# A change to a kernel

A Trainium2 kernel in Tile for eight cores. Each change is traced through the code before it is run; then its result is given, and at the end why.

## The inputs

From the reference program:

~~~python
kernel_name = 'mk_early_fusion_d1_tok_img1024_r4_e53ca8'
~~~

The reference program's inputs, by name, type and shape, before any split over the cores:

~~~text
x: bfloat16 [16, 3, 96, 96]
txt: bfloat16 [16, 32, 256]
L0_tok_cls_token: bfloat16 [1, 1, 256]
L0_tok_cls_pos_embedding: bfloat16 [1, 1, 256]
L0_tok_ln1_g: bfloat16 [768]
L0_tok_ln1_b: bfloat16 [768]
L0_tok_W: bfloat16 [768, 256]
L0_tok_bias: bfloat16 [256]
L0_tok_ln2_g: bfloat16 [256]
L0_tok_ln2_b: bfloat16 [256]
L0_attn_wq: bfloat16 [256, 256]
L0_attn_wk: bfloat16 [256, 256]
L0_attn_wv: bfloat16 [256, 256]
L0_attn_wo: bfloat16 [256, 256]
L0_ffn_gate_w: bfloat16 [8, 256]
L0_ffn_beta: bfloat16 [8]
L0_ffn_gate_proj_w: bfloat16 [8, 256, 512]
L0_ffn_up_proj_w: bfloat16 [8, 256, 512]
L0_ffn_down_proj_w: bfloat16 [8, 512, 256]
L0_ffn_shared_gate_w: bfloat16 [1, 256, 512]
L0_ffn_shared_up_w: bfloat16 [1, 256, 512]
L0_ffn_shared_down_w: bfloat16 [1, 512, 256]
~~~

## The kernel

This version passes the check below.

~~~python
import numpy as np
import concourse.bass as bass
import concourse.tile as tile
from concourse import mybir
from concourse.kernels.custom_comms.operand import DstId, remote_transfer
from concourse.libnrt import PhysicalAddress, get_dma_mask_from_physical, logical_to_physical_core_id
ACT = mybir.ActivationFunctionType
ALU = mybir.AluOpType
AX = mybir.AxisListType
BF = mybir.dt.bfloat16
F32 = mybir.dt.float32
FH = mybir.dt.float16
T = 69
NP = 36
EPS = 1e-5
def input_shard_spec():
    eight = ("core_a", "core_b", "hbm")
    return {"x": (eight, None, None, None), "txt": (eight, None, None)}
def _tables():
    bf = mybir.dt.np(BF)
    def pack(items, rows):
        cols, parts, pos = {}, [], 0
        for name, arr in items:
            full = np.zeros((rows, arr.shape[1]), np.float32)
            full[: arr.shape[0]] = arr
            cols[name] = (pos, arr.shape[1])
            parts.append(full)
            pos += arr.shape[1]
        return np.concatenate(parts, 1), cols
    eye = np.eye(128, dtype=np.float32)
    rot = np.zeros((128, 128), np.float32)
    for i in range(0, 128, 2):
        rot[i + 1, i] = -1.0
        rot[i, i + 1] = 1.0
    m8 = np.zeros((128, 8), np.float32)
    for h in range(8):
        m8[16 * h : 16 * h + 16, h] = 1
    rep = np.zeros((16, 2, 3, 112), np.float32)
    for s_ in range(2):
        for c in range(3):
            for p in range(16):
                rep[p, s_, c, 64 * s_ + 16 * c + p] = 1
    ca, cola = pack([("M8", m8), ("IR", np.concatenate([eye, rot], 1))], 128)
    selh = np.zeros((2, 76, T), np.float32)
    for b in range(2):
        selh[b, 67, 0:NP] = 1
        selh[b, 64, NP] = selh[b, 65, NP] = 1
        for i in range(32):
            selh[b, 32 * b + i, 37 + i] = 1
    selg = np.zeros((76, 100), np.float32)
    selg[66] = 1
    selt = np.zeros((76, 8), np.float32)
    for i in range(8):
        selt[68 + i, i] = 1
    seqpos = np.concatenate([np.arange(1, 37), [0], np.arange(37, 69)])
    mq = np.where(seqpos[None, :] > seqpos[:, None], -1e30, 0.0).astype(np.float32)
    mk = np.ascontiguousarray(mq.T)
    omega = 1.0 / 10000.0 ** (np.arange(64, dtype=np.float64) / 63)
    y, x = np.meshgrid(np.arange(6), np.arange(6), indexing="ij")
    y = y.reshape(-1)[:, None] * omega[None]
    x = x.reshape(-1)[:, None] * omega[None]
    pe = np.concatenate([np.sin(x), np.cos(x), np.sin(y), np.cos(y)], 1).astype(np.float32)
    pet = np.zeros((T, 256), np.float32)
    pet[:NP] = pe
    cb, colb = pack(
        [("SELH0", selh[0]), ("SELH1", selh[1]), ("SELG", selg), ("SELT", selt), ("MQ", mq), ("MK", mk)], 76)
    freqs = 1.0 / 10000.0 ** (np.arange(0, 16, 2, dtype=np.float64) / 16)
    ang = seqpos[:, None] * freqs[None, :]
    cos = np.repeat(np.cos(ang), 2, axis=1).T
    sin = np.repeat(np.sin(ang), 2, axis=1).T
    cs = np.stack([np.tile(cos, (8, 1)), np.tile(sin, (8, 1))], 1)
    cs = np.concatenate([cs.reshape(128, -1), eye[:, :T]], 1)
    return rep.reshape(16, -1).astype(bf), ca.astype(bf), cola, cb.astype(bf), colb, cs.astype(np.float32), pet
def _to_rank0(arm, buf, src, sem):
    rank = arm.logical % 8
    node = arm.node_id_4 & 1
    first = (arm.logical - rank) % 128
    here = logical_to_physical_core_id(first + rank, node, trn_type="TRN2")
    there = logical_to_physical_core_id(first, node, trn_type="TRN2")
    pa = PhysicalAddress.from_phys(there)
    return remote_transfer(
        dst_ids=[DstId(rid=pa.rid, pnc=pa.pnc)],
        dma_engine_mask=get_dma_mask_from_physical(here, there),
        remote_sem=sem,
        src=src,
        dst=buf[:, rank],
    )
def _arrivals(arm):
    node = arm.node_id_4 & 1
    phys = [logical_to_physical_core_id(i, node, trn_type="TRN2") for i in range(8)]
    return sum(get_dma_mask_from_physical(p, phys[0]).bit_count() for p in phys[1:])
def kernel(tc, ins, outs):
    nc = tc.nc
    rep, ca, cola, cb_, colb, cs, pet = _tables()
    rdram = nc.inline_tensor(rep, name="ktab_r")
    adram = nc.inline_tensor(ca, name="ktab_a")
    bdram = nc.inline_tensor(cb_, name="ktab_b")
    fdram = nc.inline_tensor(cs, name="ktab_f")
    pdram = nc.inline_tensor(pet, name="ktab_p")
    mm = nc.tensor.matmul
    V_, A_, G_ = nc.vector, nc.scalar, nc.gpsimd
    def bc(ap, shape):
        return ap.broadcast_to(shape)
    with tc.sbuf_pool(name="sb", bufs=1) as sb:
        def S(shape, name, dt=BF):
            return sb.tile(shape, dt, name=name)
        X = S([112, 2, 36, 16], "X")
        Wt = S([112, 8, 256], "Wt")
        gb1 = S([16, 2, 48], "gb1")
        R = S([16, 2, 3, 112], "R")
        A = S([128, ca.shape[1]], "A")
        B = S([76, cb_.shape[1]], "B")
        CSt = S([128, 3, T], "CSt", F32)
        tt = S([76, 256], "tt")
        brow = S([1, 256], "brow")
        betab = S([T, 8], "betab")
        dum = S([128, 512], "dum")
        ones = S([128, 1], "ones")
        V_.memset(X[32:64], 0.0)
        V_.memset(dum[:], 0.0)
        V_.memset(ones[:], 1.0)
        V_.memset(Wt[32:64], 0.0)
        pe0 = S([T, 256], "pe0", F32)
        def load_x(eng, b, c):
            eng.dma_start(
                out=X[16 * c : 16 * c + 16, b].rearrange("p (g w) j -> p g (w j)", w=6),
                in_=ins["x"][b, c].rearrange("(h p) w -> p h w", p=16),
            )
        Wsrc = ins["L0_tok_W"][:, :].rearrange("(p s q c) d -> s c p q d", p=16, s=2, q=8, c=3)
        def load_w(eng, s, c):
            eng.dma_start(out=Wt[64 * s + 16 * c : 64 * s + 16 * c + 16], in_=Wsrc[s, c])
        nc.scalar.preload_act_table_set("natural_log_exp_and_others")
        nc.gpsimd.dma_start(out=R[:].rearrange("p s c d -> p (s c d)"), in_=rdram[:, :])
        nc.gpsimd.dma_start(out=gb1[:, 0], in_=ins["L0_tok_ln1_g"][:].rearrange("(p f) -> p f", p=16))
        nc.gpsimd.dma_start(out=gb1[:, 1], in_=ins["L0_tok_ln1_b"][:].rearrange("(p f) -> p f", p=16))
        load_x(nc.gpsimd, 0, 2)
        load_x(nc.gpsimd, 1, 2)
        load_x(nc.sync, 0, 0)
        load_x(nc.scalar, 0, 1)
        load_x(nc.sync, 1, 0)
        load_x(nc.scalar, 1, 1)
        load_w(nc.sync, 0, 0)
        load_w(nc.scalar, 0, 1)
        load_w(nc.sync, 1, 0)
        load_w(nc.scalar, 1, 1)
        load_w(nc.sync, 0, 2)
        load_w(nc.scalar, 1, 2)
        nc.scalar.dma_start(out=B[:], in_=bdram[:, :])
        nc.scalar.dma_start(out=pe0[:], in_=pdram[:, :])
        nc.gpsimd.dma_start(out=brow[:], in_=ins["L0_tok_bias"][:].unsqueeze(0))
        nc.gpsimd.dma_start(out=tt[66:67], in_=ins["L0_tok_ln2_g"][:].unsqueeze(0))
        nc.gpsimd.dma_start(out=tt[67:68], in_=ins["L0_tok_ln2_b"][:].unsqueeze(0))
        nc.gpsimd.dma_start(out=tt[65:66], in_=ins["L0_tok_cls_pos_embedding"][0])
        nc.gpsimd.dma_start(out=tt[64:65], in_=ins["L0_tok_cls_token"][0])
        nc.sync.dma_start(out=tt[0:64], in_=ins["txt"][:, :, :].rearrange("b t d -> (b t) d"))
        nc.sync.dma_start(out=A[:], in_=adram[:, :])
        wraw = {}
        for n in "kqvo":
            wraw[n] = S([128, 2, 256], "wraw_" + n)
            nc.sync.dma_start(out=wraw[n][:], in_=ins["L0_attn_w" + n][:, :].rearrange("(o p) i -> p o i", p=128))
        nc.gpsimd.dma_start(out=CSt[:].rearrange("p a t -> p (a t)"), in_=fdram[:, :])
        nc.gpsimd.dma_start(out=tt[68:76], in_=ins["L0_ffn_gate_w"][:, :])
        nc.gpsimd.dma_start(out=betab[:], in_=ins["L0_ffn_beta"][:].partition_broadcast(T))
        wg, wu, wd = [], [], []
        for e in range(9):
            if e == 0:
                gsrc, usrc, dsrc = (ins["L0_ffn_shared_%s_w" % n][0] for n in ("gate", "up", "down"))
            else:
                gsrc, usrc, dsrc = (ins["L0_ffn_%s_proj_w" % n][e - 1] for n in ("gate", "up", "down"))
            g = S([128, 2, 512], "wg%d" % e)
            u = S([128, 2, 512], "wu%d" % e)
            d = S([128, 4, 256], "wd%d" % e)
            nc.sync.dma_start(out=g[:], in_=gsrc.rearrange("(k p) m -> p k m", p=128))
            nc.sync.dma_start(out=u[:], in_=usrc.rearrange("(k p) m -> p k m", p=128))
            nc.sync.dma_start(out=d[:], in_=dsrc.rearrange("(m p) h -> p m h", p=128))
            wg.append(g)
            wu.append(u)
            wd.append(d)
        def ka(name, rows=128):
            p, n = cola[name]
            return A[0:rows, p : p + n]
        def kb(name, rows=76):
            p, n = colb[name]
            return B[0:rows, p : p + n]
        I128 = ka("IR")[:, 0:128]
        IR = ka("IR")
        I69 = ka("IR", T)[:, 0:T]
        I69F = CSt[0:T, 2]
        epsc = S([128, 1], "epsc", F32)
        V_.memset(epsc[:], EPS)
        mhalf = S([T, 1], "mhalf", F32)
        V_.memset(mhalf[:], -0.5)
        onef = S([1, 1], "onef", F32)
        V_.memset(onef[:], 1.0)
        V = [S([T, 16, 17], "V%d" % b, FH) for b in range(2)]
        every = [S([T, 8, 256], "every%d" % b) for b in range(2)]
        GX = S([112, 2, 36, 8], "GX")
        GL = S([112, 2, 36, 8], "GL")
        X2 = S([112, 2, 36, 8], "X2")
        XP = S([112, 2, 36, 8], "XP", F32)
        I128F = S([128, 128], "I128F", F32)
        t2T = S([128, 2, 128], "t2T", F32)
        varT = S([128, 128], "varT", F32)
        V_.memset(t2T[:], 0.0)
        V_.memset(varT[:], 1.0)
        M8 = S([128, 8, T], "M8", FH)
        for b in range(2):
            G_.memset(V[b][:], 1.0)
            G_.memset(every[b][:], 0.0)
        with tc.psum_pool(name="pa", bufs=1) as ps:
            def P1(shape, name):
                return ps.tile(shape, F32, name=name, tag="one", bufs=6)
            man = tc.manual_schedule(engines={mybir.EngineType.PE, mybir.EngineType.DVE, mybir.EngineType.Activation})
            man.__enter__()
            def rstd_of(out, var, eps, power=-0.5):
                A_.activation(out, var, ACT.Ln, bias=eps)
                A_.activation(out, out, ACT.Exp, scale=power)
            def dummy(n):
                for i in range(n):
                    mm(dps[:, 0:256], lhsT=dum[:, 0:128], rhs=dum[:, 0:256], start=True, stop=True)
            dps = ps.tile([128, 512], F32, name="dps", tag="acc0", bufs=1)
            dummy(15)
            gbp = [P1([112, 8], "gbp%d" % i) for i in range(2)]
            gbv = gb1[:].rearrange("p i (s q c) -> p i s q c", s=2, c=3)
            for i in range(2):
                for s_ in range(2):
                    for c in range(3):
                        mm(gbp[i][:], lhsT=R[:, s_, c], rhs=gbv[:, i, s_, :, c], start=(s_ + c == 0), stop=(s_ + c == 3))
            gbb = S([112, 2, 8], "gbb")
            for b in range(2):
                V_.tensor_copy(X[64:112, b, :, 0:8], X[0:48, b, :, 8:16])
            V_.tensor_copy(gbb[:, 0], gbp[0][:])
            V_.tensor_tensor(GX[:], X[:, :, :, 0:8], bc(gbb[:, 0:1].unsqueeze(1), [112, 2, 36, 8]), op=ALU.mult)
            V_.tensor_tensor(XP[:], X[:, :, :, 0:8], bc(gbb[:, 0:1].unsqueeze(1), [112, 2, 36, 8]), op=ALU.mult)
            A_.activation(X2[:], X[:, :, :, 0:8], ACT.Square)
            A_.activation(gbb[:, 1], gbp[1][:], ACT.Copy)
            gct = P1([128, 2, 2], "gct")
            sB = [P1([128, 2, 36], "sB%d" % i) for i in range(2)]
            def sums(i, src):
                for k in range(8):
                    mm(sB[i][:], lhsT=bc(ones[0:112], [112, 128]), rhs=src[:, :, :, k], start=(k == 0), stop=(k == 7))
            dummy(2)
            sums(0, X)
            dummy(3)
            sums(1, X2)
            for c in range(2):
                for k in range(8):
                    mm(gct[:, c], lhsT=Wt[:, k, 128 * c : 128 * c + 128], rhs=gbb[:, :, k],
                       start=(c == 0 and k == 0), stop=False, skip_group_check=True)
            zt = P1([128, 2, 2, 36], "zt")
            for c in range(2):
                for k in range(8):
                    mm(zt[:, c], lhsT=Wt[:, k, 128 * c : 128 * c + 128], rhs=GX[:, :, :, k],
                       start=(c == 0 and k == 0), stop=False, skip_group_check=True)
            for c in range(2):
                mm(gct[:, c, 1:2], lhsT=brow[:, 128 * c : 128 * c + 128], rhs=ones[0:1],
                   start=False, stop=(c == 1), skip_group_check=True)
            gcs = S([128, 2, 2], "gcs", F32)
            negmu = S([128, 72], "negmu", F32)
            musq = S([128, 72], "musq", F32)
            std1 = S([128, 72], "std1", F32)
            v0 = S([128, 2, 72], "v0", F32)
            epst = S([100, 1], "epst", F32)
            def flat(ap):
                return ap.rearrange("p b t -> p (b t)")
            def toks(t):
                return t[:].rearrange("p (b t) -> p b t", b=2)[:, :, 0:36]
            vT = toks(varT)
            def lo(k):
                V_.tensor_tensor(GL[:, :, :, k : k + 4], XP[:, :, :, k : k + 4], GX[:, :, :, k : k + 4], op=ALU.subtract)
            V_.tensor_scalar(negmu[:], flat(sB[0][:]), -1.0 / 768, None, op0=ALU.mult)
            A_.activation(musq[:], flat(sB[0][:]), ACT.Square, scale=1.0 / 768)
            V_.scalar_tensor_tensor(
                vT, sB[1][:], 1.0 / 768, musq[:].rearrange("p (b t) -> p b t", b=2), op0=ALU.mult, op1=ALU.subtract
            )
            lo(0)
            A_.activation(std1[:].rearrange("p (b t) -> p b t", b=2), vT, ACT.Ln, bias=epsc[:])
            A_.activation(std1[:], std1[:], ACT.Exp, scale=0.5)
            lo(4)
            A_.activation(gcs[:], gct[:], ACT.Copy)
            for k in range(8):
                for c in range(2):
                    mm(zt[:, c], lhsT=Wt[:, k, 128 * c : 128 * c + 128], rhs=GL[:, :, :, k],
                       start=False, stop=(c == 1 and k == 7), skip_group_check=True)
            A_.activation(I128F[:], I128, ACT.Copy)
            g2t = P1([100, 257], "g2")
            g2 = g2t[:, 0:256]
            mm(g2, lhsT=kb("SELG")[64:68], rhs=tt[64:68], start=True, stop=True)
            hpt = P1([T, 2, 256], "hpt")
            hp = hpt[:]
            for b in range(2):
                mm(hp[:, b], lhsT=kb("SELH%d" % b)[0:68], rhs=tt[0:68], start=True, stop=True, skip_group_check=True)
            V_.tensor_tensor(v0[:], bc(negmu[:].unsqueeze(1), [128, 2, 72]), bc(gcs[:, :, 0:1], [128, 2, 72]), op=ALU.mult)
            for c in range(2):
                V_.scalar_tensor_tensor(v0[:, c], std1[:], gcs[:, c, 1:2], v0[:, c], op0=ALU.mult, op1=ALU.add)
            for c in range(2):
                V_.tensor_tensor(
                    t2T[:, c].rearrange("p (b t) -> p b t", b=2)[:, :, 0:36],
                    v0[:, c].rearrange("p (b t) -> p b t", b=2), zt[:, c], op=ALU.add,
                )
            wqk = S([128, 2, 2, 2, 2, 128], "wqk")
            wv = S([128, 2, 256], "wv")
            wo = S([128, 2, 256], "wo")
            gT = S([128, 2, 8], "gT")
            def prep_qk(i, ic, copy):
                p = P1([128, 2, 2, 128], "wp")
                for o in range(2):
                    mm(p[:, o], lhsT=wraw["qk"[i]][:, o, 128 * ic : 128 * ic + 128], rhs=IR, start=True, stop=True)
                copy(wqk[:, ic, i], p[:].rearrange("p o r d -> p r o d"))
            def prep_vo(n, dst, copy):
                p = P1([128, 2, 256], "wp")
                for ic in range(2):
                    for o in range(2):
                        mm(
                            p[:, ic, 128 * o : 128 * o + 128],
                            lhsT=wraw[n][:, o, 128 * ic : 128 * ic + 128],
                            rhs=I128,
                            start=True,
                            stop=True,
                        )
                copy(dst[:], p[:])
            def acopy(out, in_):
                A_.activation(out, in_, ACT.Copy)
            h = [S([T, 256], "h%d" % b, F32) for b in range(2)]
            bst = S([100, 6], "bst", F32)
            mv2 = S([100, 2], "mv2", F32)
            rs2 = S([100, 1], "rs2", F32)
            t3 = S([100, 256], "t3", F32)
            g2s = S([100, 256], "g2s", F32)
            A_.activation(g2s[:], g2, ACT.Copy)
            prep_qk(1, 0, acopy)
            mm(g2t[:, 256:257], lhsT=varT[:, 0:100], rhs=I128F[:, 0:1], start=True, stop=True)
            t2p = P1([100, 256], "t2p")
            for c in range(2):
                mm(t2p[:, 128 * c : 128 * c + 128], lhsT=t2T[:, c, 0:100], rhs=I128F[:], start=True, stop=True)
            prep_qk(1, 1, acopy)
            for b in range(2):
                V_.tensor_tensor(h[b][:], hp[:, b], pe0[:], op=ALU.add)
            V_.tensor_scalar(epst[:], g2t[:, 256:257], EPS, EPS, op0=ALU.add, op1=ALU.mult)
            V_.bn_stats(bst[:], t2p[:, 0:256])
            V_.bn_aggr(mv2[:], bst[:])
            rstd_of(rs2[:], mv2[:, 1:2], epst[:])
            prep_qk(0, 0, acopy)
            V_.scalar_tensor_tensor(t3[:], t2p[:, 0:256], mv2[:, 0:1], g2s[:], op0=ALU.subtract, op1=ALU.mult)
            prep_qk(0, 1, acopy)
            G_.tensor_copy(M8[:], bc(ka("M8").unsqueeze(2), [128, 8, T]))
            def LN2(b):
                lo = 64 * b
                V_.scalar_tensor_tensor(
                    h[b][0:36], t3[lo : lo + 36], rs2[lo : lo + 36], h[b][0:36], op0=ALU.mult, op1=ALU.add
                )
            norms, live = {}, {}
            def LNS(src, name, b):
                LNT(src, name, b)
                LNR(name, b)
            def LNT(src, name, b, late=False):
                st = S([T, 6], "%sst_%d" % (name, b), F32)
                mv = S([T, 2], "%smv_%d" % (name, b), F32)
                rs = S([T, 1], "%srs_%d" % (name, b), F32)
                norms[name, b] = mv, rs
                V_.bn_stats(st[:], src[:])
                if not late:
                    V_.bn_aggr(mv[:], st[:])
                return lambda: V_.bn_aggr(mv[:], st[:])
            def LNR(name, b, pool=False):
                mv, rs = norms[name, b]
                if pool:
                    V_.tensor_scalar(mv[:, 1:2], mv[:, 1:2], EPS, None, op0=ALU.add)
                    G_.tensor_tensor(rs[:], mv[:, 1:2], mhalf[:], op=ALU.pow)
                else:
                    rstd_of(rs[:], mv[:, 1:2], epsc[0:T])
            def LNA(dst, src, name, b):
                mv, rs = norms[name, b]
                V_.tensor_scalar(dst[:], src[:], mv[:, 0:1], rs[:], op0=ALU.subtract, op1=ALU.mult)
            def FLIP(key, src, n):
                p = live[key] = P1([128, n, T], "flip")
                for k in range(n):
                    mm(p[:, k], lhsT=src[:, 128 * k : 128 * k + 128], rhs=I69F, start=True, stop=True)
            def vcopy(out, in_):
                V_.tensor_copy(out, in_)
            def SPLIT(dst, key, copy=None):
                p = live[key]
                (copy or acopy)(dst[:, 0], p[:])
                V_.tensor_tensor(dst[:, 1], p[:], dst[:, 0], op=ALU.subtract)
            two = range(2)
            xnw = [S([128, 2, 2, T], "xn%d" % b, FH) for b in two]
            xn = [t[:, 0] for t in xnw]
            cbr = [S([128, 8, 70], "cbr%d" % b, FH) for b in two]
            xc = [S([128, 8, 2, 70], "xc%d" % b, FH) for b in two]
            h1 = [S([T, 256], "h1_%d" % b, F32) for b in two]
            xa = [S([T, 256], "xa_%d" % b, F32) for b in two]
            xf = [S([T, 256], "xf_%d" % b, F32) for b in two]
            xaT = [S([128, 2, 2, T], "xaT%d" % b, FH) for b in two]
            rc = [S([128, 2, 4, T], "rc_%d" % b, F32) for b in two]
            qkT = [S([128, 2, 2, T], "qkT%d" % b, FH) for b in two]
            kx = [S([128, 2, 8, T], "kx%d" % b, FH) for b in two]
            negmax = [S([T, 4, 4], "negmax_%d" % b) for b in two]
            PT = [S([T, 4, 4, T], "PT_%d" % b, FH) for b in two]
            On = [S([T, 2, 128], "On_%d" % b, F32) for b in two]
            OT = [S([128, 2, 2, T], "OT_%d" % b, FH) for b in two]
            rec = [S([T, 2, 8], "rec_%d" % b, F32) for b in two]
            def QK(b):
                for r in range(2):
                    qk = live["qk", b, r] = P1([128, 4, T], "qk")
                    for i in (1, 0):
                        for o in range(2):
                            for k in range(2):
                                mm(
                                    qk[:, i * 2 + o],
                                    lhsT=wqk[:, k, i, r, o, :],
                                    rhs=xaT[b][:, 0, k],
                                    start=(k == 0),
                                    stop=(k == 1),
                                )
            def VV(b):
                vp = ps.tile([T, 256], F32, name="vp", tag="acc1", bufs=1)
                for w in range(2):
                    for k in range(2):
                        mm(vp[:], lhsT=xaT[b][:, w, k], rhs=wv[:, k, :], start=(k + w == 0), stop=(k + w == 2))
                A_.activation(V[b][:, :, 0:16], vp[:].rearrange("t (h d) -> t h d", h=16), ACT.Copy)
            def RC(b, r):
                V_.tensor_tensor(rc[b][:, r], live["qk", b, r][:], bc(CSt[:, r : r + 1], [128, 4, T]), op=ALU.mult)
            def RA(b):
                V_.tensor_tensor(qkT[b][:].rearrange("p i o t -> p (i o) t"), rc[b][:, 0], rc[b][:, 1], op=ALU.add)
            def KX(b, o):
                (G_ if o else V_).tensor_tensor(kx[b][:, o], bc(qkT[b][:, 1, o : o + 1], [128, 8, T]), M8[:], op=ALU.mult)
            def SC(b, u):
                sc = live["sc", b, u] = P1([T, 4, T], "sc")
                o, j = u // 2, u % 2
                mm(sc[:], lhsT=I69, rhs=bc(kb("MQ", T).unsqueeze(1), [T, 4, T]), start=True, stop=False)
                mm(sc[:], lhsT=qkT[b][:, 0, o, :], rhs=kx[b][:, o, 4 * j : 4 * j + 4, :], start=False, stop=True)
            def MX(b, u):
                V_.tensor_reduce(negmax[b][:, u], live["sc", b, u][:], axis=AX.X, op=ALU.max, negate=True)
            def ST(b, u):
                sT = live["sT", b, u] = P1([T, 4, T], "sT")
                o, j = u // 2, u % 2
                mm(sT[:], lhsT=I69, rhs=bc(kb("MK", T).unsqueeze(1), [T, 4, T]), start=True, stop=False, skip_group_check=True)
                for hd in range(4):
                    mm(sT[:, hd], lhsT=kx[b][:, o, 4 * j + hd, :], rhs=qkT[b][:, 0, o, :], start=False, stop=False, skip_group_check=True)
                for hd in range(4):
                    mm(sT[:, hd], lhsT=bc(negmax[b][:, u, hd : hd + 1], [T, T]), rhs=I69, start=False, stop=(hd == 3), skip_group_check=True)
            def EX(b, u):
                A_.activation(PT[b][:, u], live["sT", b, u][:], ACT.Exp, scale=0.25)
            def AV(b, u):
                if u % 2 == 0:
                    live["av", b, u // 2] = P1([T, 8, 17], "av")
                av = live["av", b, u // 2]
                for hd in range(4):
                    mm(av[:, 4 * (u % 2) + hd, :], lhsT=PT[b][:, u, hd, :], rhs=V[b][:, 4 * u + hd, :], start=True, stop=True)
            def RE(b, o):
                V_.reciprocal(rec[b][:, o], live["av", b, o][:, :, 16])
            def NM(b, o, inv=True):
                av = live["av", b, o]
                if inv:
                    RE(b, o)
                V_.tensor_tensor(
                    On[b][:, o].rearrange("t (h d) -> t h d", h=8),
                    av[:, :, 0:16],
                    bc(rec[b][:, o].unsqueeze(2), [T, 8, 16]),
                    op=ALU.mult,
                )
            def FO(b, o):
                FLIP(("ot", b, o), On[b][:, o], 1)
            def FS(b, o, copy=None):
                SPLIT(OT[b][:, :, o : o + 1], ("ot", b, o), copy)
            def WO(b):
                wp = live["wo", b] = P1([T, 256], "wop")
                for k in range(2):
                    for w in range(2):
                        mm(wp[:], lhsT=OT[b][:, w, k], rhs=wo[:, k], start=(k + w == 0), stop=(k + w == 2))
            def RES(b):
                V_.tensor_tensor(h1[b][:], live["wo", b][:], h[b][:], op=ALU.add)
            bl = [S([T, 8], "bl_%d" % b, F32) for b in two]
            top = [S([T, 8], "top_%d" % b, F32) for b in two]
            sg = [S([T, 8], "sg_%d" % b, F32) for b in two]
            ce = [S([T, 8], "ce_%d" % b) for b in two]
            def GATE(b):
                lg = live["lg", b] = P1([T, 8], "lg")
                for i in range(2):
                    for k in range(2):
                        mm(lg[:], lhsT=xnw[b][:, i, k], rhs=gT[:, k, :], start=(k + i == 0), stop=(k + i == 2))
            def PICK(b, between=(None, None)):
                lg = live["lg", b]
                V_.tensor_tensor(bl[b][:], lg[:], betab[:], op=ALU.add)
                A_.activation(sg[b][:], lg[:], ACT.Tanh, scale=0.5)
                if between[0]:
                    between[0]()
                V_.max(top[b][:], bl[b][:])
                V_.tensor_scalar(sg[b][:], sg[b][:], 0.5, 0.5, op0=ALU.mult, op1=ALU.add)
                if between[1]:
                    between[1]()
                V_.scalar_tensor_tensor(ce[b][:], bl[b][:], top[b][:, 1:2], sg[b][:], op0=ALU.is_ge, op1=ALU.mult)
            def SPREAD(b):
                for g in range(2):
                    cbp = P1([128, 4, T], "cbp")
                    for e in range(4):
                        mm(cbp[:, e], lhsT=bc(ce[b][:, 4 * g + e : 4 * g + e + 1], [T, 128]), rhs=I69, start=True, stop=True)
                    acopy(cbr[b][:, 4 * g : 4 * g + 4, 0:T], cbp[:])
            def XC(b, g):
                V_.tensor_tensor(
                    xc[b][:, 4 * g : 4 * g + 4, :, 0:T],
                    bc(xn[b][:, :, 0:T].unsqueeze(1), [128, 4, 2, T]),
                    bc(cbr[b][:, 4 * g : 4 * g + 4, 0:T].unsqueeze(2), [128, 4, 2, T]),
                    op=ALU.mult,
                )
            acc = []
            def UG(e, b, act=True):
                G = P1([128, 4 * T], "G")[:]
                for m in range(4):
                    for k in range(2):
                        mm(G[:, m * T : m * T + T], lhsT=wg[e][:, k, 128 * m : 128 * m + 128], rhs=xn[b][:, k, 0:T], start=(k == 0), stop=(k == 1))
                live["G", e, b] = G
                if act:
                    SL(e, b)
            def SL(e, b):
                sl = live["sl", e, b] = sb.tile([128, 4 * T], BF, name="sl", tag="sl", bufs=6)
                A_.activation(sl[:], live["G", e, b], ACT.Silu)
            def UU(e, b, mul=True):
                U = P1([128, 4 * T], "U")[:]
                for m in range(4):
                    for k in range(2):
                        rhs = xn[b][:, k, 0:T] if e == 0 else xc[b][:, e - 1, k, 0:T]
                        mm(U[:, m * T : m * T + T], lhsT=wu[e][:, k, 128 * m : 128 * m + 128], rhs=rhs, start=(k == 0), stop=(k == 1))
                live["U", e, b] = U
                if mul:
                    MUL(e, b)
            def MUL(e, b):
                hh = live["hh", e, b] = sb.tile([128, 4, T], BF, name="hh", tag="hh", bufs=6)
                V_.tensor_tensor(hh[:].rearrange("p m t -> p (m t)"), live["sl", e, b][:], live["U", e, b], op=ALU.mult)
            def UP(e, b):
                UG(e, b)
                UU(e, b)
            def keep(n):
                for i in range(n):
                    mm(acc[1][:], lhsT=dum[:, 0:128], rhs=dum[:, 0 : 2 * T], start=True, stop=True)
            DIRECT = ((8, 1),)
            def UPH(e, b):
                live["hh", e, b] = []
                for half in range(2):
                    ms = (2 * half, 2 * half + 1)
                    G, U = P1([128, 2, T], "G"), P1([128, 2, T], "U")
                    for w, dst, x in ((wg[e], G, xn[b]), (wu[e], U, xc[b][:, e - 1])):
                        for m in ms:
                            for k in range(2):
                                mm(dst[:, m % 2], lhsT=w[:, k, 128 * m : 128 * m + 128], rhs=x[:, k, 0:T], start=(k == 0), stop=(k == 1))
                    sl = sb.tile([128, 2, T], BF, name="slh", tag="slh", bufs=2)
                    hh = sb.tile([128, 2, T], BF, name="hhh", tag="hhh", bufs=2)
                    live["hh", e, b].append(hh)
                    A_.activation(sl[:], G[:], ACT.Silu)
                    V_.tensor_tensor(hh[:], sl[:], U[:], op=ALU.mult)
            def DOWN(e, b):
                hh = live["hh", e, b]
                if (e, b) in DIRECT:
                    fo = live["fo", b] = [P1([T, 128], "fo%d" % m) for m in range(2)]
                    for ks in ((0, 1), (2, 3)):
                        for m in range(2):
                            for k in ks:
                                mm(fo[m][:], lhsT=hh[k // 2][:, k % 2], rhs=wd[e][:, k, 128 * m : 128 * m + 128],
                                   start=(k == 0), stop=False, skip_group_check=True)
                    return
                last = 8 - b
                for m in range(2):
                    for k in range(4):
                        mm(
                            acc[b][:, m], lhsT=wd[e][:, k, 128 * m : 128 * m + 128], rhs=hh[:, k],
                            start=(e == 0 and k == 0 and m == 0), stop=(e == last and k == 3 and m == 1),
                            skip_group_check=True,
                        )
            h2 = [S([128, 2, T], "h2_%d" % b, FH) for b in two]
            def TAKE(b):
                A_.activation(h2[b][:], acc[b][:], ACT.Copy)
            def TURN(b):
                if b == 0:
                    live["fo", b] = [P1([T, 128], "fo%d" % m) for m in range(2)]
                fo = live["fo", b]
                for m in range(2):
                    mm(fo[m][:], lhsT=h2[b][:, m], rhs=I128, start=(b == 0), stop=True, skip_group_check=True)
            def SEND(b):
                for m in range(2):
                    part = slice(128 * m, 128 * m + 128)
                    V_.tensor_tensor(every[b][:, 0, part], live["fo", b][m][:], h1[b][:, part], op=ALU.add)
                for arm in tc.SwitchCoreId([mybir.EngineType.Pool], n=512):
                    if arm.logical % 8:
                        co.remote_dma_fused([_to_rank0(arm, every[b], every[b][:, 0], co.sems[b].sem)])
                    else:
                        co.wait_entry_barrier(synchronizes=[every[b][:]])
                        co.wait_inc(co.sems[b], _arrivals(arm), acquire=[every[b][:]])
                dst = out[b]
                for lo, hi, at, eng in ((0, 36, 1, nc.sync), (36, 37, 0, nc.scalar if b else nc.sync), (37, 69, 37, nc.gpsimd)):
                    eng.dma_start(out=dst[at : at + hi - lo], in_=every[b][lo:hi])
            dummy(6)
            LN2(0)
            LNS(h[0], "a", 0)
            prep_vo("v", wv, acopy)
            LN2(1)
            LNA(xa[0], h[0], "a", 0)
            dummy(6)
            prep_vo("o", wo, acopy)
            ttp = P1([128, 2, 8], "ttp")
            for k in range(2):
                mm(ttp[:, k, :], lhsT=tt[:, 128 * k : 128 * k + 128], rhs=kb("SELT"), start=True, stop=True)
            dummy(4)
            FLIP("xa0", xa[0], 2)
            dummy(3)
            LNT(h[1], "a", 1)
            SPLIT(xaT[0], "xa0")
            LNR("a", 1)
            LNA(xa[1], h[1], "a", 1)
            A_.activation(gT[:], ttp[:], ACT.Copy)
            QK(0)
            RC(0, 0)
            VV(0)
            FLIP("xa1", xa[1], 2)
            dummy(2)
            RC(0, 1)
            acopy(xaT[1][:, 0], live["xa1"][:])
            RA(0)
            KX(0, 0)
            KX(0, 1)
            QK(1)
            V_.tensor_tensor(xaT[1][:, 1], live["xa1"][:], xaT[1][:, 0], op=ALU.subtract)
            RC(1, 0)
            SC(0, 0)
            SC(0, 1)
            VV(1)
            MX(0, 0)
            MX(0, 1)
            RC(1, 1)
            RA(1)
            seq = [(b, u) for b in two for u in range(4)]
            NS = len(seq)
            def pe_step(t):
                if 3 < t < NS - 2:
                    SC(*seq[t + 2])
                if t < NS:
                    ST(*seq[t])
                if t < 4:
                    SC(*seq[t + 2])
                if 0 <= t - 1 < NS:
                    AV(*seq[t - 1])
            def dve_mx(t):
                if t + 2 < NS:
                    MX(*seq[t + 2])
            def act_ex(t):
                if t < NS:
                    EX(*seq[t])
            pe_step(0); act_ex(0); dve_mx(0); KX(1, 0); KX(1, 1)
            pe_step(1); act_ex(1); dve_mx(1)
            pe_step(2); act_ex(2); dve_mx(2)
            pe_step(3); act_ex(3); NM(0, 0); dve_mx(3)
            SC(*seq[6])
            AV(*seq[3])
            NM(0, 1)
            MX(*seq[6])
            ST(*seq[4])
            EX(*seq[4])
            FO(0, 0); FS(0, 0)
            FO(0, 1); FS(0, 1)
            SC(*seq[7])
            MX(*seq[7])
            ST(*seq[5])
            EX(*seq[5])
            WO(0)
            RES(0); LNT(h1[0], "f", 0)
            ST(*seq[6])
            EX(*seq[6])
            AV(*seq[4])
            AV(*seq[5])
            NM(1, 0)
            ST(*seq[7])
            EX(*seq[7])
            dummy(1)
            AV(*seq[6])
            LNR("f", 0)
            dummy(2)
            AV(*seq[7])
            nc.scalar.preload_act_table_set("silu_and_others")
            RE(1, 1)
            FO(1, 0)
            dummy(3)
            LNA(xf[0], h1[0], "f", 0)
            FLIP("xf0", xf[0], 2)
            NM(1, 1, inv=False)
            FS(1, 0, vcopy)
            FO(1, 1)
            acopy(OT[1][:, 0, 1:2], live["ot", 1, 1][:])
            vcopy(xnw[0][:, 0], live["xf0"][:])
            dummy(1)
            V_.tensor_tensor(xnw[0][:, 1], live["xf0"][:], xnw[0][:, 0], op=ALU.subtract)
            FS(1, 1, lambda *_: None)
            co_ = tc.collective(replica_groups=[list(range(8))], shared_outs=[e[:] for e in every], sems=2)
            co = co_.__enter__()
            acc.extend(ps.tile([128, 2, T], F32, name="acc%d" % b, tag="acc%d" % b, bufs=1) for b in two)
            UG(0, 0, act=False)
            UU(0, 0, mul=False)
            GATE(0)
            WO(1)
            SL(0, 0)
            PICK(0)
            MUL(0, 0)
            UG(1, 0)
            UG(2, 0)
            SPREAD(0)
            RES(1)
            aggr = LNT(h1[1], "f", 1, late=True)
            XC(0, 0)
            aggr()
            LNR("f", 1, pool=True)
            XC(0, 1)
            UG(3, 0)
            DOWN(0, 0)
            UG(4, 0)
            UG(5, 0)
            UU(1, 0)
            UU(2, 0)
            LNA(xf[1], h1[1], "f", 1)
            UU(3, 0)
            UU(4, 0)
            DOWN(1, 0)
            DOWN(2, 0)
            FLIP("xf1", xf[1], 2)
            acopy(xnw[1][:, 0], live["xf1"][:])
            V_.tensor_tensor(xnw[1][:, 1], live["xf1"][:], xnw[1][:, 0], op=ALU.subtract)
            UU(5, 0)
            DOWN(3, 0)
            UG(0, 1)
            GATE(1)
            PICK(1)
            UU(0, 1)
            DOWN(4, 0)
            UG(6, 0)
            UU(6, 0)
            SPREAD(1)
            DOWN(5, 0)
            XC(1, 0)
            XC(1, 1)
            DOWN(0, 1)
            out = outs[0][:, :, :].rearrange("(r b) t d -> b t r d", b=2)
            order = [(1, 1), (7, 0), (2, 1), (8, 0), (3, 1), (4, 1), (5, 1), (6, 1), (7, 1), (8, 1)]
            prev = (6, 0)
            for unit in order:
                UG(*unit)
                UU(*unit)
                if unit == (7, 1):
                    UPH(8, 1)
                if unit == (4, 1):
                    TURN(0)
                    SEND(0)
                DOWN(*prev)
                if prev == (8, 0):
                    TAKE(0)
                prev = unit
                if unit == (7, 1):
                    break
            DOWN(7, 1)
            TAKE(1)
            DOWN(8, 1)
            TURN(1)
            SEND(1)
            man.__exit__(None, None, None)
            co_.__exit__(None, None, None)
~~~

## The check

Each version is built for the chip and then run in the instruction-level simulator with its race detector on. The run must end, and the outputs must be finite and agree with the reference within bounds. A version can fail by a data race, a semaphore race, a deadlock, NaN or inf, wrong values, a read of memory that it has not written, or a refusal by the build. The simulator fills memory that was never written with NaN and refuses most reads of bytes that still belong to an earlier tile. Tile gives a tile its slot at its first write; tiles of one tag take their slots in the order in which the code first writes them, while other ready work may be reordered; a deadlock over slots is found when the kernel is built. The race detector takes semaphore waits and drains, with what follows from them, as order. Queue order serves between TensorE's matmuls and transposes, except in the row-tile case below; on another engine it does not order a compute instruction's write after an earlier compute instruction's read, whatever the distance. It also counts as data races, when nothing orders them, two engines on one PSUM bank and 32-partition quadrant, reads included; two matmuls from different row tiles of one tiling mode into one bank and quadrant; and two Pool instructions in which different Q7 cores both read or both write the same 16 partitions, the cores being counted from each operand's start partition. A wait on an engine's compute instruction covers its earlier compute instructions. Most reads of SBUF or PSUM bytes last written under another tensor's name are refused, padding included.

## Change 1, to the kernel above

~~~diff
--- before.py
+++ after.py
@@ -463,13 +463,16 @@
                 FLIP(("ot", b, o), On[b][:, o], 1)
             def FS(b, o, copy=None):
                 SPLIT(OT[b][:, :, o : o + 1], ("ot", b, o), copy)
+            def WH(b):
+                wp = live["wo", b] = ps.tile([T, 256], F32, name="wop%d" % b, tag="acc1", bufs=1)
+                acopy(wp[:], h[b][:])
             def WO(b):
-                wp = live["wo", b] = P1([T, 256], "wop")
+                wp = live["wo", b]
                 for k in range(2):
                     for w in range(2):
-                        mm(wp[:], lhsT=OT[b][:, w, k], rhs=wo[:, k], start=(k + w == 0), stop=(k + w == 2))
+                        mm(wp[:], lhsT=OT[b][:, w, k], rhs=wo[:, k], start=False, stop=(k + w == 2), skip_group_check=True)
             def RES(b):
-                V_.tensor_tensor(h1[b][:], live["wo", b][:], h[b][:], op=ALU.add)
+                acopy(h1[b][:], live["wo", b][:])
             bl = [S([T, 8], "bl_%d" % b, F32) for b in two]
             top = [S([T, 8], "top_%d" % b, F32) for b in two]
             sg = [S([T, 8], "sg_%d" % b, F32) for b in two]
@@ -551,19 +554,19 @@
             def DOWN(e, b):
                 hh = live["hh", e, b]
                 if (e, b) in DIRECT:
-                    fo = live["fo", b] = [P1([T, 128], "fo%d" % m) for m in range(2)]
+                    fo = live["fo", b]
                     for ks in ((0, 1), (2, 3)):
                         for m in range(2):
                             for k in ks:
-                                mm(fo[m][:], lhsT=hh[k // 2][:, k % 2], rhs=wd[e][:, k, 128 * m : 128 * m + 128],
-                                   start=(k == 0), stop=False, skip_group_check=True)
+                                mm(fo[m], lhsT=hh[k // 2][:, k % 2], rhs=wd[e][:, k, 128 * m : 128 * m + 128],
+                                   start=False, stop=False, skip_group_check=True)
                     return
                 last = 8 - b
                 for m in range(2):
                     for k in range(4):
                         mm(
                             acc[b][:, m], lhsT=wd[e][:, k, 128 * m : 128 * m + 128], rhs=hh[:, k],
-                            start=(e == 0 and k == 0 and m == 0), stop=(e == last and k == 3 and m == 1),
+                            start=(b == 1 and e == 0 and k == 0 and m == 0), stop=(e == last and k == 3 and m == 1),
                             skip_group_check=True,
                         )
             h2 = [S([128, 2, T], "h2_%d" % b, FH) for b in two]
@@ -571,14 +574,17 @@
                 A_.activation(h2[b][:], acc[b][:], ACT.Copy)
             def TURN(b):
                 if b == 0:
-                    live["fo", b] = [P1([T, 128], "fo%d" % m) for m in range(2)]
+                    live["fo", b] = [P1([T, 128], "fo%d" % m)[:] for m in range(2)]
                 fo = live["fo", b]
                 for m in range(2):
-                    mm(fo[m][:], lhsT=h2[b][:, m], rhs=I128, start=(b == 0), stop=True, skip_group_check=True)
+                    mm(fo[m], lhsT=h2[b][:, m], rhs=I128, start=(b == 0), stop=True, skip_group_check=True)
             def SEND(b):
                 for m in range(2):
                     part = slice(128 * m, 128 * m + 128)
-                    V_.tensor_tensor(every[b][:, 0, part], live["fo", b][m][:], h1[b][:, part], op=ALU.add)
+                    if b:
+                        (acopy if m else vcopy)(every[b][:, 0, part], live["fo", b][m])
+                        continue
+                    V_.tensor_tensor(every[b][:, 0, part], live["fo", b][m], h1[b][:, part], op=ALU.add)
                 for arm in tc.SwitchCoreId([mybir.EngineType.Pool], n=512):
                     if arm.logical % 8:
                         co.remote_dma_fused([_to_rank0(arm, every[b], every[b][:, 0], co.sems[b].sem)])
@@ -654,6 +660,7 @@
             MX(*seq[6])
             ST(*seq[4])
             EX(*seq[4])
+            WH(0)
             FO(0, 0); FS(0, 0)
             FO(0, 1); FS(0, 1)
             SC(*seq[7])
@@ -661,24 +668,24 @@
             ST(*seq[5])
             EX(*seq[5])
             WO(0)
-            RES(0); LNT(h1[0], "f", 0)
+            LNT(live["wo", 0], "f", 0)
             ST(*seq[6])
             EX(*seq[6])
             AV(*seq[4])
+            ST(*seq[7])
+            LNR("f", 0)
+            EX(*seq[7])
             AV(*seq[5])
             NM(1, 0)
-            ST(*seq[7])
-            EX(*seq[7])
-            dummy(1)
             AV(*seq[6])
-            LNR("f", 0)
+            FO(1, 0)
+            nc.scalar.preload_act_table_set("silu_and_others")
+            LNA(xf[0], live["wo", 0], "f", 0)
+            RES(0)
             dummy(2)
             AV(*seq[7])
-            nc.scalar.preload_act_table_set("silu_and_others")
             RE(1, 1)
-            FO(1, 0)
-            dummy(3)
-            LNA(xf[0], h1[0], "f", 0)
+            dummy(2)
             FLIP("xf0", xf[0], 2)
             NM(1, 1, inv=False)
             FS(1, 0, vcopy)
@@ -690,7 +697,9 @@
             FS(1, 1, lambda *_: None)
             co_ = tc.collective(replica_groups=[list(range(8))], shared_outs=[e[:] for e in every], sems=2)
             co = co_.__enter__()
-            acc.extend(ps.tile([128, 2, T], F32, name="acc%d" % b, tag="acc%d" % b, bufs=1) for b in two)
+            acc.append(ps.tile([128, 2, T], F32, name="acc0", tag="acc0", bufs=1))
+            V_.memset(acc[0][:], 0.0)
+            WH(1)
             UG(0, 0, act=False)
             UU(0, 0, mul=False)
             GATE(0)
@@ -701,8 +710,8 @@
             UG(1, 0)
             UG(2, 0)
             SPREAD(0)
+            aggr = LNT(live["wo", 1], "f", 1, late=True)
             RES(1)
-            aggr = LNT(h1[1], "f", 1, late=True)
             XC(0, 0)
             aggr()
             LNR("f", 1, pool=True)
@@ -714,6 +723,7 @@
             UU(1, 0)
             UU(2, 0)
             LNA(xf[1], h1[1], "f", 1)
+            acc.append(ps.tile([128, 2, T], F32, name="acc1", tag="acc1", bufs=1))
             UU(3, 0)
             UU(4, 0)
             DOWN(1, 0)
@@ -743,6 +753,10 @@
                 UU(*unit)
                 if unit == (7, 1):
                     UPH(8, 1)
+                    fot = ps.tile([T, 2, 128], F32, name="fot", tag="acc0", bufs=1)
+                    fo = live["fo", 1] = [fot[:, m] for m in range(2)]
+                    for m in range(2):
+                        acopy(fo[m], h1[1][:, 128 * m : 128 * m + 128])
                 if unit == (4, 1):
                     TURN(0)
                     SEND(0)
~~~

### Trace

1. The hunks, in order.
 - `WH(b)` is new: it takes a [69,256] F32 PSUM tile under tag `acc1` (bufs=1), and ScalarE copies `h[b]` into it. `WO` now accumulates there with `start=False`, and `RES` becomes a ScalarE copy to `h1`.
 - `DOWN`: unit (8,1) uses a given `fo` with `start=False`. The `acc[0]` groups lose their start flag.
 - `TURN` and `SEND`: `fo` holds access patterns. For b=1, `SEND` copies, half on VectorE and half on ScalarE.
 - Schedule: `WH(0)` is placed after `EX(*seq[4])`. `LNT` and `LNA` of b=0 read the PSUM tile. `FO(1,0)`, `ST(7)`, `LNR` and the table preload move, and dummies are trimmed.
 - `acc0` is created and zeroed by VectorE, and `WH(1)` follows. `LNT` b=1 reads PSUM before `RES(1)`. `acc1` is created after `LNA(xf[1]...)`.
 - `fot` [69,2,128] under tag `acc0` is seeded from `h1[1]`.

2. Written-bits for `wop0`. Does `start=False` add onto the ScalarE seed or overwrite it? The Trainium skill's PSUM page says engine writes neither set nor clear the bits, and that a seed survives only where the bit is set.
 - The earlier user of `acc1` is `vp` [69,256]. Its first matmul has `start=(k + w == 0)`, which clears the bank for quadrants 0-2 and sets columns 0..255; the rest leave them set.
 - `wop0` has the same shape, the same single-slot tag and the same quadrants. All 256 columns are set, so the four matmuls of `WO(0)` add to `h[0]`.
 - Nothing with a start flag touches that bank before `WH(1)`, so `WO(1)` adds as well.
 - The first `start=True` afterwards is `DOWN(0,1)`, with `b == 1 and e == 0 and k == 0 and m == 0`, after `wop1` is finished.

3. Bits for `acc0` and `fot`. `dps` was written by `dummy` over `dps[:, 0:256]` with M=128 and `start=True`, so columns 0..255 are set in all four quadrants.
 - `acc[0]` covers columns 0..137. Its seed is 0, which is correct either way.
 - Would a start flag in `DOWN(0,0)` have cleared columns 138..255, which `fot` needs? For b=0 the new expression is always false, so no clear happens.
 - `fot` uses 2*128 = 256 columns on 69 partitions, all set. `DOWN(8,1)` and `TURN(1)` (`start=(b == 0)` is False) add onto `h1[1]`.
 - The result is h1 + expert 8 + the transposed `acc[1]`, matching the old `SEND` addition. `SEND(1)` rightly drops `h1`.

4. Slot order in the two single-slot tags.
 - `acc1`: `vp` (0), `vp` (1), `wop0`, `wop1`, `acc1`. `vp` (1) is last read by the `V[b]` copy, long before `WH(0)`. `wop0` is last read by `RES(0)`, before `WH(1)`. `wop1` is last read by `RES(1)`, before `DOWN(0,1)`.
 - `acc0`: `dps`, `acc0`, `fot`. The last dummies precede the collective, and `keep` is never called.
 - Is `TAKE(0)` before `fot`? The loop runs unit (1,1) with prev (6,0); (7,0) with (1,1); (2,1) with (7,0); (8,0) with (2,1); (3,1) with (8,0), where `TAKE(0)` runs. `fot` is first written at unit (7,1), four trips later. No inversion.

5. Tag `one`, six slots, in the reordered stretch. After `EX(7)` the live tile is `av` (1,0), which `NM(1,0)` frees. `AV(6)` then opens `av` (1,1), and `FO(1,0)` holds a flip tile until `FS(1,0, vcopy)`. `FLIP("xf0")` makes three. `NM(1,1)` frees one, and `FO(1,1)` again makes three.
 - The later part loses `wop` and the b=1 `fo` pair. In the last trip, `UPH` opens two G and two U tiles, freed in pairs.
 - At no point does an allocation need a reader later in program order, so no cycle forms.

6. Same-engine reuse on ScalarE, where queue order does not order a write after a read. Three pairs are new.
 - `vp` copy to `WH(0)`: `AV(0)` on TensorE waits for `EX(0)`, which follows the copy. `EX(2)` waits for `ST(2)`, issued after `AV(0)`. `WH(0)` follows `EX(2)`, so the order exists even without a direct wait.
 - `TAKE(0)` to the `fot` seed: `TURN(0)` waits for `TAKE(0)`, and the `SL` for (5,1) waits on matmuls issued after that. Ordered.
 - `RES(0)` to `WH(1)`: between them stands `acopy(OT[1][:, 0, 1:2], ...)`, which waits for `FO(1,1)`. TensorE took no wait on `RES(0)` by then, so no incidental path shows. The order rests on the slot: `wop1` can get its slot only after the release of `wop0`, which depends on every accessor, `RES(0)` included. Tile generates the semaphore for that dependence. This is the thinnest edge, but it is a tracked tile dependence, not a hidden one.

7. Bank conflicts. `SEND(1)` has VectorE read `fot[:,0]` and ScalarE read `fot[:,1]`: one bank, same quadrants, no data dependence. Would they overlap? Both name one tensor, and Tile serializes any same-bank pair of engines within a tensor. The base relies on this too: `negmu` on VectorE and `musq` on ScalarE both read `sB[0]`. `RES(1)` beside `bn_stats` of `wop1`, and `RES(0)` beside `LNA`, are the same shape. Closed.

8. Operand legality. `acopy` into `wp` and `fo[m]` writes F32 to PSUM, a 4-byte dtype. The `acc[0]` memset is F32 on VectorE. `bn_stats` and `tensor_scalar` on `wop` take one PSUM tensor, and their scalars lie in SBUF. `fot[:, m]` is already an access pattern, and `mm(fo[m], ...)` no longer slices it. The b=0 list adds `[:]`, so both branches agree. All tiles fit one 2 KiB bank. The accumulating matmuls carry `skip_group_check=True`.

9. Who writes before a read. `wop` gets all 69x256 from `acopy` under its own name; `fot` gets two halves of 128; `acc0` gets a full memset. Partitions 69..95 are never read. `h1[0]` is written by `RES(0)` before `SEND(0)`. `h1[1]` is written by `RES(1)` before `LNA(xf[1])` and the seed. `acc.append` for `acc1` precedes `DOWN(0,1)`, so `acc[1]` exists.

10. Activation tables. `LNR("f", 0)` and `EX(7)` both precede the moved `silu_and_others` preload. Afterwards come only Copy (the ScalarE page puts copy in every set), Tanh and Silu, until the end. `LNR("f", 1, pool=True)` avoids ScalarE. No Exp is left behind.

11. Output hand-off. In `SEND(1)`, `every[1][:, 0]` now has two writers, VectorE and ScalarE, on disjoint columns. The remote send and the DMAs read the tile, so both are tracked. Arrivals and semaphore counts are unchanged. Values stay F32 until the same BF16 rounding.

12. Weighing. No fault was met. The riskiest new access is the seeded accumulation into `fot`: the unconditional absence of a start flag for b=0, with `dps[:, 0:256]` having set all 256 columns, closes it. Second is `WH(1)` after `RES(0)`, closed by the tile release. The forecast is that the version passes.

Verdict before the run: it passes the check (chance of passing: 80 in 100).

### Result

The version passed the check.

## Why change 1 passed

A near version was refused by the build:

~~~text
ValueError: I-785 (InstMemset): outs[0], tensor 'acc0_784', is in PSUM, which the Pool engine (nc.gpsimd) cannot read or write, and the compiler refuses it. Issue this instruction on nc.vector or nc.scalar, or give it a tensor in SBUF
~~~

From that version to this one:

~~~diff
--- before.py
+++ after.py
@@ -699,5 +699,5 @@
             co = co_.__enter__()
             acc.append(ps.tile([128, 2, T], F32, name="acc0", tag="acc0", bufs=1))
-            G_.memset(acc[0][:], 0.0)
+            V_.memset(acc[0][:], 0.0)
             WH(1)
             UG(0, 0, act=False)
~~~

The easiest places to break are the three PSUM seeds. On trn2 a matmul without the start flag adds only where the written-bit is set; the Trainium skill's PSUM page states this and adds that VectorE and ScalarE writes leave the bits alone.

For `wop0` and `wop1` the bits come from `vp`, a [69,256] tile in the single-slot tag `acc1`, whose matmuls cover all 256 columns. For `fot` they come from `dummy`, which writes `dps[:, 0:256]` on 128 partitions in the single-slot tag `acc0`. Between `dps` and `fot` lies `acc[0]`, 2*69 = 138 columns. A start flag in `DOWN(0, 0)` would clear the whole bank and leave columns 138 to 255 clear, so most of the second half of the `h1[1]` seed would be overwritten. `start=(b == 1 and e == 0 and k == 0 and m == 0)` prevents that.

With no start flag, `acc[0]` needs a zero seed, given by `V_.memset(acc[0][:], 0.0)`. The near version differs only in the engine: `G_.memset(acc[0][:], 0.0)`. Its message names `InstMemset`, `acc0_784` and the Pool engine, and the PSUM page says the same: GpSimd cannot touch PSUM. VectorE may write it, here as F32, a 4-byte dtype. What the near version would have computed is not run.

The trace in hindsight. Steps 2 and 3 decided it by following the written-bits from `vp` and `dps`; step 8 checked the memset's engine, the point on which the near version failed. Step 10 holds: `EX(7)` and `LNR("f", 0)` precede the preload, and after it ScalarE runs only Copy, Tanh and Silu. Step 5 counts one tile too many at `FO(1,1)`: `FS(1, 0, vcopy)` stands before it in the code and ends the use of the `FO(1,0)` tile, so in program order two tiles are live there, not three; the limit of six is not reached either way. Step 6 leaned on Tile's slot release for `RES(0)` before `WH(1)`, and step 7 on Tile's same-tensor bank tracking; the pass settles both for the simulator, not for the chip.

To carry over. When a PSUM accumulation is seeded by VectorE or ScalarE with no start flag, find the last matmuls that set the bits for every seeded column and quadrant, check that no start flag in that bank comes between, and check that the seeding engine can reach PSUM.
